# Two transformer layers with self-attention, cross-attention and a gated feed-forward

A Trainium2 kernel in raw Bass, and a series of changes to it. Each change is traced through the code, then its result is given.

The kernel runs `L` = 2 layers over `B` = 4 batch entries, keeping one entry's activations in `X`, and each engine runs its own copy of the loops. Attention handles `G` = 5 groups of four heads: the sync queue stages keys and queries into `KS` and `QS`, which have two halves chosen by group parity, and the tensor engine computes scores twice, once for the row maxima and once for the weights. The negated maxima pass through `MT` into spare rows of `QS`, so the second score product already has them subtracted before `Exp`. The feed-forward runs `FM` = 10 chunks, its weights arriving in two halves of `wff1`. Counting semaphores order the work, among them `bank_ready` and `bank_free` for four PSUM banks, `slot_ready` and `slot_free` for a ring of three more, and `staged`, `max_in` and `wff1_in` for transfers.

## The inputs

The reference program's inputs, by name, type and shape:

~~~text
x: float32 [4, 512, 320]
ctx_768: float32 [4, 1601, 192]
L0_xattn_n1_g: float32 [320]
L0_xattn_n1_b: float32 [320]
L0_xattn_q1: float32 [320, 320]
L0_xattn_k1: float32 [320, 320]
L0_xattn_v1: float32 [320, 320]
L0_xattn_o1_w: float32 [320, 320]
L0_xattn_o1_b: float32 [320]
L0_xattn_n2_g: float32 [320]
L0_xattn_n2_b: float32 [320]
L0_xattn_q2: float32 [320, 320]
L0_xattn_k2: float32 [192, 320]
L0_xattn_v2: float32 [192, 320]
L0_xattn_o2_w: float32 [320, 320]
L0_xattn_o2_b: float32 [320]
L0_xattn_n3_g: float32 [320]
L0_xattn_n3_b: float32 [320]
L0_xattn_ff_w1: float32 [320, 2560]
L0_xattn_ff_b1: float32 [2560]
L0_xattn_ff_w2: float32 [1280, 320]
L0_xattn_ff_b2: float32 [320]
L1_xattn_n1_g: float32 [320]
L1_xattn_n1_b: float32 [320]
L1_xattn_q1: float32 [320, 320]
L1_xattn_k1: float32 [320, 320]
L1_xattn_v1: float32 [320, 320]
L1_xattn_o1_w: float32 [320, 320]
L1_xattn_o1_b: float32 [320]
L1_xattn_n2_g: float32 [320]
L1_xattn_n2_b: float32 [320]
L1_xattn_q2: float32 [320, 320]
L1_xattn_k2: float32 [192, 320]
L1_xattn_v2: float32 [192, 320]
L1_xattn_o2_w: float32 [320, 320]
L1_xattn_o2_b: float32 [320]
L1_xattn_n3_g: float32 [320]
L1_xattn_n3_b: float32 [320]
L1_xattn_ff_w1: float32 [320, 2560]
L1_xattn_ff_b1: float32 [2560]
L1_xattn_ff_w2: float32 [1280, 320]
L1_xattn_ff_b2: float32 [320]
~~~

## The kernel

This version passes the check below. Parts that the changes do not touch are left out, as marked.

~~~python
from contextlib import ExitStack
import concourse.bass as bass
from concourse import mybir
F32 = mybir.dt.float32
F32R = mybir.dt.float32r
ALU = mybir.AluOpType
ACT = mybir.ActivationFunctionType
AX_X = mybir.AxisListType.X
P = 128
B, T, D = 4, 512, 320
L = 2
J, C = 1601, 192
H, DH = 20, 16
F = 4 * D
EPS = 1e-5
HG = 4
G = H // HG
TT = T // P
KC = 3
DC = [(c * P, min(P, D - c * P)) for c in range(KC)]
CC = C // 2
JP = J + 1
JT = (J + P - 1) // P
JN = [(n, min(512, JP - n)) for n in range(0, JP, 512)]
FM = F // P
RING = 3
DRING = 4
QK_RING = 3
class Attn:
    def __init__(self, keys, key_rows, units, pieces, mt_at, stage, slot0, kt0, num0):
        self.keys = keys
        self.kt = len(key_rows)
        self.key_rows = key_rows
        self.units = units
        self.pieces = pieces
        self.turn_at, self.spread_at = ([p[2] for p in pieces].index(kind) for kind in ("turn", "spread"))
        self.mt_at = mt_at
        self.mt_last = mt_at == self.kt - 1
        self.stage = stage
        self.slots = 4 * self.kt + 2
        self.slot0, self.kt0, self.num0 = slot0, kt0, num0
    def turn_slot(self, g):
        if isinstance(g, int) and g == 0:
            return self.slot0
        return g * self.slots + (self.slot0 + 1 - self.slots + 4 * (self.mt_at + 1))
    def bank_at(self, g):
        return g * (2 * len(self.pieces)) + (POS[self.stage] + 2 * len(self.units))
HALF = 802
SELF_UNITS = [(h, (q, q + 1), 0, T) for h in range(HG) for q in range(0, TT, 2)]
CROSS_UNITS = [(h, (q,), n, min(HALF, JP - n)) for h in range(HG) for q in range(TT) for n in (0, HALF)]
SELF_PIECES = [(0, 1, "unit"), (0, 3, "unit"), (0, 4, "turn"), (1, 0, "unit"), (1, 1, "spread"), (1, 3, "unit"),
               (1, 4, "unit"), (2, 1, "unit"), (2, 3, "unit"), (3, 1, "unit")]
CROSS_PIECES = [(0, 3, "turn"), (1, 0, "spread"), (1, 3, "unit"), (1, 4, "unit")]
CROSS_PIECES += [(k, place, "unit") for k in range(2, 12) for place in (1, 3, 4)]
SELF = Attn(T, [P] * TT, SELF_UNITS, SELF_PIECES, 3, "max1", 0, 0, 0)
CROSS = Attn(JP, [min(P, J - k * P) for k in range(JT)], CROSS_UNITS, CROSS_PIECES, 11,
             "max2", G * SELF.slots, G * SELF.kt, G)
assert all(len(a.pieces) == len(a.units) + 2 for a in (SELF, CROSS))
SLOTS = G * (SELF.slots + CROSS.slots)
KTS = G * (SELF.kt + CROSS.kt)
GROUPS = 2 * G
KT_CREDIT = 2 + TT
assert SELF.slots % RING == 0 and CROSS.slots % RING == 0 and SELF.kt0 % 2 == 0 and CROSS.kt0 % 2 == 0
STAGES = [("t1", KC, 1, 0), ("q1", KC, 1, 0), ("k1", KC, 1, 0), ("v1", TT, 1, 3),
# ... lines 65 to 68 left out
POS, COUNT, WIDTH, SKIP = {}, {}, {}, {}
BANKS = 0
for _name, _n, _w, _skip in STAGES:
    POS[_name], COUNT[_name], WIDTH[_name], SKIP[_name] = BANKS, _n, _w, _skip
    BANKS += _n * _w + _skip
assert BANKS % DRING == 0 and all(POS[s] % DRING == 0 for s in ("max1", "max2", "ff1"))
def done(stage, i=None):
    return POS[stage] + (COUNT[stage] if i is None else i + 1) * WIDTH[stage]
def begin(stage, i):
    return POS[stage] + (i + 1) * WIDTH[stage]
def step(stage, i):
    return WIDTH[stage] + (SKIP[stage] if i == COUNT[stage] - 1 else 0)
KEY_JOBS = [(c, n, cols) for n, cols in JN for c in range(KC)]
ROW_JOBS = [(c, 0, T) for c in range(KC)]
QK0 = {"q1": 0, "k1": KC, "q2": 2 * KC, "k2": 3 * KC}
QK_TILES = 3 * KC + len(KEY_JOBS)
assert QK_TILES % QK_RING == 0
STACK = {"q": (0, 1, 0), "k": (0, 0, 1)}
K_ROWS = 3 * DH
Q_ROWS = 64
STAGE_DMAS = 4
STORE_DMAS = 3
SMALL = ["q1", "k1", "v1", "q2"]
def blocks_kernel(nc, x, ctx_in, w, out):
    es = ExitStack()
    with es:
        def sb(name, shape, dt=F32):
            return es.enter_context(nc.sbuf_tensor(name, shape, dt))
        def sem(name):
            return es.enter_context(nc.semaphore(name))
# ... lines 99 to 106 left out
        X = sb("X", [P, TT, D])
        XN = sb("XN", [P, TT, D])
        HN = sb("HN", [P, TT, D])
# ... lines 110 to 113 left out
        CT = sb("CT", [P, JT, C])
        cT_OA = sb("cT_OA", [P, 2 * JP])
        cT = cT_OA[0:CC, :].rearrange("p (c n) -> p c n", c=2)
        OA = cT_OA[:, 0:(G + 1) * T].rearrange("p (g n) -> p g n", g=G + 1)
        V_uT = sb("V_uT", [P, FM * T])
        V = V_uT[:, 0:JT * D].rearrange("p (k n) -> p k n", k=JT)
        uT = V_uT[:, :].rearrange("p (m n) -> p m n", m=FM)
        KS = sb("KS", [P, 2, 2, JP], F32R)
        QS = sb("QS", [P, 2, HG, T], F32R)
        VS = sb("VS", [P, 2, JT, HG, 32])
        ET = sb("ET", [P, 2, HG, T])
        QK = ET[:, :, :, :].rearrange("p a h n -> p (a h) n")
        OU = sb("OU", [P, T])
        RD = sb("RD", [P, TT, HG])
        mx = sb("mx", [P, TT, HG, 2])
        nm = sb("nm", [P, TT, HG])
        MS = sb("MS", [P, TT, 2, 2, 2])
        MT = sb("MT", [2 * HG, T])
# ... lines 132 to 134 left out
        pd = [es.enter_context(nc.psum_tensor(f"pd{i}", [P, 2, 512], F32)) for i in range(DRING // 2)]
        pr = [es.enter_context(nc.psum_tensor(f"pr{i}", [P, 512], F32)) for i in range(RING)]
        po = es.enter_context(nc.psum_tensor("po", [P, 512], F32))
        def bank(pos):
            return pd[(pos % DRING) // 2][:, pos % 2, :]
        def split_tile(q, part, rows, cols):
            return QK[0:rows, 2 * (q % QK_RING) + part, 0:cols]
        scr = {k: nc.dram_tensor("scr_" + k, (H, Q_ROWS if k[0] == "q" else K_ROWS, JP if k == "k2" else T), F32,
# ... lines 143 to 157 left out
        stats_done = sem("stats_done")
        mean_done = sem("mean_done")
        var_done = sem("var_done")
        rstd_done = sem("rstd_done")
        norm_done = sem("norm_done")
        bias_done = sem("bias_done")
        staged = sem("staged")
        vals_staged = sem("vals_staged")
        keys_done = sem("keys_done")
        sums_out = sem("sums_out")
        max_steps = sem("max_steps")
        max_in = sem("max_in")
        gate_done = sem("gate_done")
        x_stored = sem("x_stored")
        passed = sem("passed")
        block = es.enter_context(nc.Block())
        def alone(eng):
            eng.sem_inc(passed, 1)
        def pairs(eng, group):
            with eng.Fori(0, G // 2) as i:
                group(i * 2, 0)
                group(i * 2 + 1, 1)
            group(G - 1, 0)
        W_LOADS = 4 * KC + 2 * HG + 2 + 3 + 6 * KC + 2
# ... lines 182 to 184 left out
        CONSTS = 6
        @block.sync
        def _(sp):
# ... lines 188 to 196 left out
            for par in range(2):
                for pair in range(2):
                    for e in (0, 64):
                        sp.dma_start(KS[e + 3 * DH:e + 3 * DH + 2, par, pair, :].bitcast(F32), ones
                                     ).then_inc(ones_in, 16)
            sp.wait_ge(zeroed, len(cleared))
            for k in ("q1", "q2"):
                for h in (0, H // 2):
# ... lines 205 to 208 left out
            def load_entry(b):
                full = (JT - 1) * P
                sp.dma_start(XN[:, :, :], out[bass.ds(b, 1)].rearrange("b (t p) d -> p (b t) d", p=P)
                             ).then_inc(x_in, 16)
                sp.dma_start(CT[:, 0:JT - 1, :], ctx_in[bass.ds(b, 1), 0:full, :].rearrange(
                    "b (t p) c -> p (b t) c", p=P)).then_inc(ctx_loaded, 16)
                sp.dma_start(CT[0:J - full, JT - 1, :], ctx_in[bass.ds(b, 1), full:J, :].rearrange(
                    "b p c -> (b p) c")).then_inc(ctx_loaded, 16)
            load_entry(0)
            with sp.Fori(0, L) as l:
                def load(dst, src):
                    sp.dma_start(dst, src).then_inc(w_in, 16)
                def layer(name):
                    a = w[name]
                    return a[bass.ds(l, 1)].rearrange(
                        "l " + " ".join("abc"[:len(a.shape) - 1]) + " -> (l a) " + " ".join("bc"[:len(a.shape) - 2]))
# ... lines 225 to 242 left out
                with sp.Fori(0, B) as b:
                    it = l * B + b
                    entry = out[bass.ds(b, 1)].rearrange("b (t p) d -> p (b t) d", p=P)
                    def store(kind, jobs):
                        for i, (c, n0, cols) in enumerate(jobs):
                            q, (r, m) = QK0[kind] + i, DC[c]
                            sp.wait_ge(bank_free, it * BANKS + DRING + done(kind, i))
                            for k, part in enumerate(STACK[kind[0]]):
                                sp.dma_start(scr[kind][r // DH:(r + m) // DH, k * DH:(k + 1) * DH, n0:n0 + cols],
                                             split_tile(q, part, m, cols)).then_inc(stored[q % QK_RING], 16)
                    def wait_stored(tiles):
                        for s in range(QK_RING):
                            n = (tiles - s + QK_RING - 1) // QK_RING
                            sp.wait_ge(stored[s], it * (16 * STORE_DMAS * QK_TILES // QK_RING) + 16 * STORE_DMAS * (1 + n))
                            alone(sp)
                    def attention(a, qs, ks):
                        def group(g, par):
                            if not (isinstance(g, int) and g == 0):
                                sp.wait_ge(slot_ready, it * SLOTS + g * a.slots + (a.slot0 - a.slots + 1))
                            for e in range(2):
                                sp.dma_start(KS[64 * e:64 * e + K_ROWS, par, :, 0:a.keys].bitcast(F32),
                                             ks[bass.ds(g * HG + e, HG // 2, 2), :, :].rearrange("h r n -> r h n")
                                             ).then_inc(staged, 16)
                                sp.dma_start(QS[64 * e:64 * e + Q_ROWS, par, e::2, :].bitcast(F32),
                                             qs[bass.ds(g * HG + e, HG // 2, 2), :, :].rearrange("h r n -> r h n")
                                             ).then_inc(staged, 16)
                            sp.wait_ge(slot_free, it * SLOTS + RING + 1 + a.turn_slot(g))
                            for e in range(2):
                                r = 64 * e + K_ROWS
                                sp.dma_start(QS[r:r + 2, par, e::2, :].bitcast(F32), MT[4 * e:4 * e + 4, :]
                                             ).then_inc(max_in, 16)
                        group(0, 0)
                        with sp.Fori(0, G // 2) as i:
                            group(i * 2 + 1, 1)
                            group(i * 2 + 2, 0)
                    def load_ff1(m, a):
                        for v in range(2):
                            for c, (r, rows) in enumerate(DC):
                                sp.dma_start(wff1[0:rows, a, c, v, :],
                                             w["ff_w1"][bass.ds(l, 1), r:r + rows, bass.ds(m * P + v * F, P)
                                                        ].rearrange("l p n -> (l p) n")).then_inc(wff1_in[a], 16)
                    store("q1", ROW_JOBS)
                    store("k1", ROW_JOBS)
                    wait_stored(QK0["q2"])
                    attention(SELF, scr["q1"], scr["k1"])
                    store("q2", ROW_JOBS)
                    store("k2", KEY_JOBS)
                    wait_stored(QK_TILES)
                    sp.wait_ge(bias_done, it * (3 * TT) + TT)
                    alone(sp)
                    sp.wait_ge(bank_free, it * BANKS + DRING + done("tc"))
                    alone(sp)
                    load_entry((b + 1) % B)
                    for a in range(2):
                        load_ff1(a, a)
                    attention(CROSS, scr["q2"], scr["k2"])
                    with sp.Fori(0, FM // 2 - 1) as i:
                        for a in range(2):
                            m = i * 2 + a
                            sp.wait_ge(bank_ready, it * BANKS + m * 2 + (POS["ff1"] + 2))
                            load_ff1(m + 2, a)
                    sp.wait_ge(bank_free, it * BANKS + DRING + BANKS)
                    sp.dma_start(entry, X[:, :, :]).then_inc(x_stored, 16)
                    sp.wait_ge(x_stored, it * 16 + 32)
                    alone(sp)
            sp.wait_ge(x_in, 16 * (L * B + 1))
            sp.wait_ge(ctx_loaded, 32 * (L * B + 1))
        @block.gpsimd
        def _(pool):
# ... lines 312 to 317 left out
            gp.memset(CT[:, :, :], 1.0).then_inc(consts, 1)
            pool.wait_ge(zeroed, len(cleared))
            gp.affine_select(out=ident[:, :], in_=ident[:, :], compare_op=ALU.not_equal, fill=1.0,
                             base=0, pattern=[[-1, P]], channel_multiplier=1).then_inc(consts, 1)
            of_head = sel[:, :].rearrange("p (a m) -> p a m", a=HG)
            gp.affine_select(out=of_head, in_=of_head, compare_op=ALU.not_equal, fill=1.0,
                             base=-DH, pattern=[[-32, HG], [0, 32]], channel_multiplier=1).then_inc(consts, 1)
            gp.memset(VS[:, :, :, :, DH:DH + 1], 1.0).then_inc(consts, 1)
            with pool.Fori(0, L) as l:
                pool.wait_ge(w_in, l * (16 * W_LOADS) + 16 * W_LOADS)
                alone(pool)
                with pool.Fori(0, B) as b:
# ... lines 330 to 343 left out
                    def attention(a, stage):
                        def stage_values(g, par):
                            pool.wait_ge(keys_done, it * KTS + g * a.kt + (KT_CREDIT + a.kt0 - a.kt))
                            alone(pool)
                            for k in range(0, a.kt, 4):
                                n = min(4, a.kt - k)
                                ins = gp.tensor_copy(VS[:, par, k:k + n, :, 0:DH],
                                                     V[:, k:k + n, bass.ds(g * (HG * DH), HG * DH)].rearrange(
                                                         "p k (h d) -> p k h d", h=HG))
                            ins.then_inc(vals_staged, 1)
                        pool.wait_ge(bank_free, it * BANKS + DRING + done(stage))
                        alone(pool)
                        pairs(pool, stage_values)
# ... lines 357 to 362 left out
        def _(act):
            act.sem_inc(slot_free, RING)
            act.sem_inc(sums_out, 1)
            with act.Fori(0, L) as l:
                act.wait_ge(w_in, l * (16 * W_LOADS) + 16 * W_LOADS)
                with act.Fori(0, B) as b:
                    it = l * B + b
                    def high(kind, jobs, scale):
                        for i, (c, n0, cols) in enumerate(jobs):
                            q, m = QK0[kind] + i, DC[c][1]
                            act.wait_ge(bank_ready, it * BANKS + done(kind, i))
                            act.wait_ge(stored[q % QK_RING], it * (16 * STORE_DMAS * QK_TILES // QK_RING) + 16 * STORE_DMAS * (1 + q // QK_RING))
                            nc.scalar.activation(split_tile(q, 0, m, cols).bitcast(F32R),
                                                 bank(POS[kind] + i)[0:m, 0:cols], ACT.Copy, scale=scale
                                                 ).then_inc(high_ready, 1)
                    def attention(a):
                        def turn(g, r, slot):
                            act.wait_ge(max_in, it * (32 * GROUPS) + g * 32 + 32 * (a.num0 + 1))
                            act.wait_ge(slot_ready, it * SLOTS + slot + 2)
                            nc.scalar.copy(MT[:, :], pr[r % RING][0:2 * HG, :]
                                           ).then_inc(slot_free, 2 if a.mt_last and r else 1)
                        def group(g, par, last=False):
                            r, slot = 1, g * a.slots + (a.slot0 + 1)
                            for k, m in enumerate(a.key_rows):
                                act.wait_ge(keys_done, it * KTS + g * a.kt + (a.kt0 + k + KT_CREDIT - 1))
                                for h in range(HG):
                                    act.wait_ge(slot_ready, it * SLOTS + slot + 2)
                                    skip = k == a.kt - 1 and h == HG - 1 and (last or not a.mt_last)
                                    nc.scalar.activation(ET[0:m, (par * a.kt + k) % 2, h, :], pr[r % RING][0:m, :],
                                                         ACT.Exp).then_inc(slot_free, 2 if skip else 1)
                                    r, slot = r + 1, slot + 1
                                if k == a.mt_at and not last and not a.mt_last:
                                    turn(g + 1, r, slot)
                                    r, slot = r + 1, slot + 1
                            act.wait_ge(keys_done, it * KTS + g * a.kt + (a.kt0 + a.kt + KT_CREDIT))
                            divided = 4 if last else 2 * (a.spread_at + 1)
                            act.wait_ge(bank_free, it * BANKS + a.bank_at(g) + (divided + DRING))
                            nc.scalar.copy(OU[:, :], po[:, :]).then_inc(sums_out, 1)
                            if a.mt_last and not last:
                                turn(g + 1, r, slot)
                        turn(0, 0, a.slot0)
                        with act.Fori(0, G // 2) as i:
                            group(i * 2, 0)
                            group(i * 2 + 1, 1)
                        group(G - 1, 0, last=True)
                    high("q1", ROW_JOBS, DH ** -0.5)
                    high("k1", ROW_JOBS, 1.0)
# ... lines 410 to 413 left out
                    with act.Fori(0, FM // 2) as i:
                        for j in range(2):
                            m = i * 2 + j
                            act.wait_ge(bank_ready, it * BANKS + m * 2 + (POS["ff1"] + 1))
                            act.wait_ge(bank_free, it * BANKS + m * 2 + (POS["ff1"] + DRING - 2))
                            nc.scalar.activation(ET[:, 0, j, :], bank(2 * j), ACT.Gelu,
                                                 bias=b1col[:, 1, bass.ds(m, 1)]).then_inc(gate_done, 1)
        @block.vector
        def _(dve):
            v = nc.vector
            dve.sem_inc(bank_free, DRING)
            with dve.Fori(0, L) as l:
                dve.wait_ge(w_in, l * (16 * W_LOADS) + 16 * W_LOADS)
                alone(dve)
                with dve.Fori(0, B) as b:
                    it = l * B + b
                    def normalise(i):
# ... lines 431 to 442 left out
                        for c, (r, m) in enumerate(DC):
                            dve.wait_ge(bank_ready, it * BANKS + done(stage, c))
                            v.tensor_scalar(hT[0:m, c, :], bank(POS[stage] + c)[0:m, :], gcol[0:m, i, 0, c:c + 1],
                                            gcol[0:m, i, 1, c:c + 1], ALU.mult, ALU.add
                                            ).then_inc(bank_free, step(stage, c))
                    def low(kind, jobs, scale):
                        for i, (c, n0, cols) in enumerate(jobs):
                            q, m = QK0[kind] + i, DC[c][1]
                            dve.wait_ge(high_ready, it * QK_TILES + q + 1)
                            v.scalar_tensor_tensor(split_tile(q, 1, m, cols), bank(POS[kind] + i)[0:m, 0:cols],
                                                   scale, split_tile(q, 0, m, cols), ALU.mult, ALU.subtract
                                                   ).then_inc(bank_free, step(kind, i))
                    def take_values(stage, rows, groups):
                        dve.wait_ge(vals_staged, it * GROUPS + groups + 1)
                        for k, m in enumerate(rows):
                            dve.wait_ge(bank_ready, it * BANKS + done(stage, k))
                            v.tensor_copy(V[0:m, k, :], bank(POS[stage] + k)[0:m, 0:D]
                                          ).then_inc(bank_free, step(stage, k))
                    def attention(a):
                        def reduce(u, at, i):
                            h, qts, n0, cols = a.units[u]
                            dve.wait_ge(bank_ready, it * BANKS + at + (2 * i + 2))
                            both = pd[i % 2]
                            if a is SELF:
                                v.reduce_max(mx[:, qts[0]:qts[0] + 2, h, 0], both[:, :, 0:cols], AX_X
                                             ).then_inc(bank_free, 2)
                            else:
                                v.reduce_max(mx[:, qts[0], h, n0 // HALF:n0 // HALF + 1],
                                             both[:, :, :].rearrange("p a n -> p (a n)")[:, 0:cols], AX_X
                                             ).then_inc(bank_free, 2)
                        def minus_maxima(g, end):
                            dve.wait_ge(bank_free, it * BANKS + end + DRING)
                            by_parity = nm[:, :, :].rearrange("p t (b e) -> p t e b", e=2)
                            v.tensor_reduce(nm[:, :, :], mx[:, :, :, 0:1 if a is SELF else 2], AX_X, ALU.max,
                                            negate=True).then_inc(max_steps, 1)
                            dve.wait_ge(max_steps, it * (3 * GROUPS) + g * 3 + (3 * a.num0 + 1))
                            v.tensor_copy(MS[:, :, :, 0, :].bitcast(F32R), by_parity).then_inc(max_steps, 1)
                            dve.wait_ge(max_steps, it * (3 * GROUPS) + g * 3 + (3 * a.num0 + 2))
                            v.tensor_tensor(MS[:, :, :, 1, :], by_parity, MS[:, :, :, 0, :], ALU.subtract
                                            ).then_inc(max_steps, 1)
                        def invert(at, i):
                            dve.wait_ge(bank_ready, it * BANKS + at + (2 * i + 2))
                            v.reciprocal(RD[:, :, :].rearrange("p t h -> p (t h)"), pd[i % 2][:, 0, 0:TT * HG]
                                         ).then_inc(bank_free, 2)
                        def divide(g, at, i):
                            dve.wait_ge(bank_ready, it * BANKS + at + (2 * i + 2))
                            dst = OA[:, G, :] if g is G else OA[:, bass.ds(g, 1), :].rearrange("p g n -> p (g n)")
                            v.tensor_tensor(dst, pd[i % 2][:, 0, :], OU[:, :], ALU.mult).then_inc(bank_free, 2)
                        for u in range(len(a.units)):
                            reduce(u, POS[a.stage], u)
                        minus_maxima(0, done(a.stage, len(a.units) - 1))
                        with dve.Fori(0, G - 1) as g:
                            at, u = a.bank_at(g), 0
                            for i, (_, _, kind) in enumerate(a.pieces):
                                if kind == "turn":
                                    invert(at, i)
                                elif kind == "spread":
                                    divide(g, at, i)
                                else:
                                    reduce(u, at, i)
                                    u += 1
                            minus_maxima(g + 1, at + 2 * len(a.pieces))
                        for g in (G - 1, G):
                            at = a.bank_at(G - 1) + 4 * (g - (G - 1))
                            invert(at, 0)
                            divide(g, at, 1)
                    def add_to_x(stage, biases):
                        for t in range(TT):
                            dve.wait_ge(bias_done, it * (3 * TT) + TT * biases + t + 1)
                            dve.wait_ge(bank_ready, it * BANKS + done(stage, t))
                            v.tensor_tensor(X[:, t, :], bank(POS[stage] + t)[:, 0:D], X[:, t, :], ALU.add
                                            ).then_inc(bank_free, step(stage, t))
                        dve.wait_ge(bank_free, it * BANKS + DRING + done(stage))
                        alone(dve)
# ... lines 517 to 525 left out
                    for c in range(2):
                        for i, (n0, cols) in enumerate(JN):
                            j = c * len(JN) + i
                            dve.wait_ge(bank_ready, it * BANKS + done("tc", j))
                            if n0 + cols > J:
                                v.tensor_copy(cT[:, c, J:JP], bank(POS["tc"] + j)[0:CC, J - 1 - n0:J - n0])
# ... lines 532 to 539 left out
                    with dve.Fori(0, FM // 2) as i:
                        for j in range(2):
                            m = i * 2 + j
                            dve.wait_ge(bank_ready, it * BANKS + m * 2 + (POS["ff1"] + 2))
                            dve.wait_ge(gate_done, it * FM + m + 1)
                            v.scalar_tensor_tensor(uT[:, bass.ds(m, 1), :].rearrange("p m n -> p (m n)"),
                                                   bank(2 * j + 1), b1col[:, 0, bass.ds(m, 1)], ET[:, 0, j, :],
# ... lines 547 to 549 left out
        def _(pe):
            mm = nc.tensor.matmul
            pe.sem_inc(keys_done, KT_CREDIT)
            pe.sem_inc(slot_ready, 1)
            pe.wait_ge(zeroed, len(cleared))
            pe.wait_ge(consts, CONSTS)
            pe.wait_ge(ones_in, 16 * 12)
            with pe.Fori(0, L) as l:
                pe.wait_ge(w_in, l * (16 * W_LOADS) + 16 * W_LOADS)
                alone(pe)
                with pe.Fori(0, B) as b:
                    it = l * B + b
                    def turn_norm(i):
                        stage = f"t{i + 1}"
                        for c, (r, m) in enumerate(DC):
                            pe.wait_ge(bank_free, it * BANKS + begin(stage, c))
                            alone(pe)
                            for t in range(TT):
                                if c == 0:
                                    pe.wait_ge(norm_done, it * (3 * TT) + TT * i + t + 1)
                                ins = nc.tensor.transpose(bank(POS[stage] + c)[0:m, t * P:(t + 1) * P],
                                                          HN[:, t, r:r + m], ident[:, :])
                            ins.then_inc(bank_ready, step(stage, c))
                    def project(kind):
                        for c, (r, m) in enumerate(DC):
                            pe.wait_ge(bank_free, it * BANKS + begin(kind, c))
                            for k in range(KC):
                                ins = mm(bank(POS[kind] + c)[0:m, :], wsq[kind][:, k, r:r + m], hT[:, k, :],
                                         start=k == 0, stop=k == KC - 1)
                            ins.then_inc(bank_ready, step(kind, c))
                    def attention(a):
                        def unit(par, u, at, i):
                            h, qts, n0, cols = a.units[u]
                            pe.wait_ge(bank_free, it * BANKS + at + (2 * i + 2))
                            if a is SELF:
                                parts = [(q, j, 0, cols) for j, q in enumerate(qts)]
                            else:
                                parts = [(qts[0], 0, n0, 512), (qts[0], 1, n0 + 512, cols - 512)]
                            for q, j, n, width in parts:
                                ins = mm(pd[i % 2][:, j, 0:width], QS[:, par, h, q * P:(q + 1) * P],
                                         KS[:, par, h // 2, n:n + width], start=True, stop=True)
                            ins.then_inc(bank_ready, 2)
                        def turn_max(g, r, slot):
                            pe.wait_ge(slot_free, it * SLOTS + slot + 1)
                            pe.wait_ge(max_steps, it * (3 * GROUPS) + g * 3 + 3 * (a.num0 + 1))
                            for q in range(TT):
                                ins = mm(pr[r % RING][0:2 * HG, q * P:(q + 1) * P],
                                         MS[:, q, :, :, :].rearrange("p e a b -> p (e a b)"), ident[:, :],
                                         start=True, stop=True)
                            ins.then_inc(slot_ready, 2 if a.mt_last and r else 1)
                        def weigh(g, par, k, last):
                            m = a.key_rows[k]
                            for h in range(HG):
                                n = 4 * (k + 1) + (1 if k > a.mt_at and not last else 0)
                                if h == 0:
                                    pe.wait_ge(slot_free, it * SLOTS + g * a.slots + (a.slot0 + 1 + n + RING))
                                ins = mm(po[32 * h:32 * h + 32, :], VS[0:m, par, k, h, :],
                                         ET[0:m, (par * a.kt + k) % 2, h, :], start=k == 0, stop=k == a.kt - 1)
                            ins.then_inc(keys_done, 1)
                        def turn_divisors(g, at, i):
                            pe.wait_ge(sums_out, it * GROUPS + g + (a.num0 + 1))
                            pe.wait_ge(bank_free, it * BANKS + at + (2 * i + 2))
                            for q in range(TT):
                                ins = mm(pd[i % 2][:, 0, q * HG:(q + 1) * HG], OU[:, q * P:(q + 1) * P], sel[:, ::32],
                                         start=True, stop=True)
                            ins.then_inc(bank_ready, 2)
                        def spread_reciprocals(at, turn_at, i):
                            pe.wait_ge(bank_free, it * BANKS + at + max(2 * turn_at + 2 + DRING, 2 * i + 2))
                            for q in range(TT):
                                for h in range(HG):
                                    ins = mm(pd[i % 2][32 * h:32 * h + 32, 0, q * P:(q + 1) * P],
                                             RD[:, q, h:h + 1].to_broadcast([P, 32]), ident[:, :],
                                             start=True, stop=True)
                            ins.then_inc(bank_ready, 2)
                        def group(g, par, last=False):
                            r, slot = 1, g * a.slots + (a.slot0 + 1)
                            at = a.bank_at(g)
                            nxt = g + 1
                            def pieces(k, place):
                                for i, (at_k, at_place, kind) in enumerate(a.pieces):
                                    if (at_k, at_place) != (k, place):
                                        continue
                                    if kind == "turn":
                                        turn_divisors(g, at, 0 if last else i)
                                    elif kind == "spread":
                                        spread_reciprocals(at, 0 if last else a.turn_at, 1 if last else i)
                                    elif not last:
                                        u = [p[2] for p in a.pieces[:i]].count("unit")
                                        if u == 0:
                                            pe.wait_ge(staged, it * (16 * STAGE_DMAS * GROUPS)
                                                       + nxt * (16 * STAGE_DMAS) + 16 * STAGE_DMAS * (a.num0 + 1))
                                        unit(1 - par, u, at, i)
                            pe.wait_ge(max_in, it * (32 * GROUPS) + g * 32 + 32 * (a.num0 + 2))
                            for k, m in enumerate(a.key_rows):
                                for h in range(HG):
                                    pe.wait_ge(slot_free, it * SLOTS + slot + 1)
                                    skip = k == a.kt - 1 and h == HG - 1 and (last or not a.mt_last)
                                    mm(pr[r % RING][0:m, :], KS[:, par, h // 2, k * P:k * P + m], QS[:, par, h, :],
                                       start=True, stop=True).then_inc(slot_ready, 2 if skip else 1)
                                    r, slot = r + 1, slot + 1
                                    pieces(k, h)
                                if k == 1:
                                    pe.wait_ge(vals_staged, it * GROUPS + g + (a.num0 + 2))
                                if k:
                                    weigh(g, par, k - 1, last)
                                pieces(k, 4)
                                if k == a.mt_at and not last and not a.mt_last:
                                    turn_max(nxt, r, slot)
                                    r, slot = r + 1, slot + 1
                            weigh(g, par, a.kt - 1, last)
                            if a.mt_last and not last:
                                turn_max(nxt, r, slot)
                            if last:
                                turn_divisors(G, at + 4, 0)
                                spread_reciprocals(at + 4, 0, 1)
                        pe.wait_ge(staged, it * (16 * STAGE_DMAS * GROUPS) + 16 * STAGE_DMAS * (a.num0 + 1))
                        for u in range(len(a.units)):
                            unit(0, u, POS[a.stage], u)
                        turn_max(0, 0, a.slot0)
                        with pe.Fori(0, G // 2) as i:
                            group(i * 2, 0)
                            group(i * 2 + 1, 1)
                        group(G - 1, 0, last=True)
                    def project_out(kind):
                        pe.wait_ge(bank_free, it * BANKS + (DRING + POS[kind]))
                        for t in range(TT):
                            pe.wait_ge(bank_free, it * BANKS + begin(kind, t))
                            for g in range(G):
                                ins = mm(bank(POS[kind] + t)[:, 0:D], OA[:, g + 1, t * P:(t + 1) * P], wo[kind][:, g, :],
                                         start=g == 0, stop=g == G - 1)
                            ins.then_inc(bank_ready, step(kind, t))
                    turn_norm(0)
                    pe.wait_ge(bank_free, it * BANKS + (DRING + done("t1")))
                    project("q1")
                    project("k1")
                    for t in range(TT):
                        pe.wait_ge(bank_free, it * BANKS + begin("v1", t))
                        for k in range(KC):
                            ins = mm(bank(POS["v1"] + t)[:, 0:D], hT[:, k, t * P:(t + 1) * P], wsq["v1"][:, k, :],
                                     start=k == 0, stop=k == KC - 1)
                        ins.then_inc(bank_ready, step("v1", t))
                    attention(SELF)
                    project_out("o1")
# ... lines 693 to 696 left out
                    for c in range(2):
                        for i, (n0, cols) in enumerate(JN):
                            j = c * len(JN) + i
                            pe.wait_ge(bank_free, it * BANKS + begin("tc", j))
                            for k in range(n0 // P, min(JT, n0 // P + 4)):
                                m = CROSS.key_rows[k]
                                ins = nc.tensor.transpose(bank(POS["tc"] + j)[0:CC, k * P - n0:k * P - n0 + m],
                                                          CT[0:m, k, c * CC:(c + 1) * CC], ident[0:m, 0:m])
                            ins.then_inc(bank_ready, step("tc", j))
                    pe.wait_ge(bank_free, it * BANKS + (DRING + done("tc")))
                    for j, (c, n0, cols) in enumerate(KEY_JOBS):
                        r, m = DC[c]
                        pe.wait_ge(bank_free, it * BANKS + begin("k2", j))
                        for k in range(2):
                            ins = mm(bank(POS["k2"] + j)[0:m, 0:cols], wctx["k2"][:, k, r:r + m],
                                     cT[:, k, n0:n0 + cols], start=k == 0, stop=k == 1)
                        ins.then_inc(bank_ready, step("k2", j))
                    for j, m in enumerate(CROSS.key_rows):
                        pe.wait_ge(bank_free, it * BANKS + begin("v2", j))
                        for k in range(2):
                            ins = mm(bank(POS["v2"] + j)[0:m, 0:D], cT[:, k, j * P:j * P + m], wctx["v2"][:, k, :],
                                     start=k == 0, stop=k == 1)
                        ins.then_inc(bank_ready, step("v2", j))
                    attention(CROSS)
                    project_out("o2")
# ... lines 722 to 724 left out
                    with pe.Fori(0, FM // 2) as i:
                        for j in range(2):
                            m = i * 2 + j
                            pe.wait_ge(wff1_in[j], it * (16 * 2 * KC * (FM // 2)) + i * (16 * 2 * KC) + 16 * 2 * KC)
                            pe.wait_ge(bank_free, it * BANKS + m * 2 + (POS["ff1"] + 2))
                            for side in (1, 0):
                                for k in range(KC):
                                    ins = mm(bank(2 * j + 1 - side), wff1[:, j, k, side, :], hT[:, k, :],
                                             start=k == 0, stop=k == KC - 1)
                                ins.then_inc(bank_ready, 1)
                    pe.wait_ge(bank_free, it * BANKS + (DRING + done("ff1")))
                    for t in range(TT):
                        pe.wait_ge(bank_free, it * BANKS + begin("ff2", t))
# ... lines 738 to 741 left out
_W = ["n1_g", "n1_b", "q1", "k1", "v1", "o1_w", "o1_b", "n2_g", "n2_b", "q2", "k2", "v2", "o2_w", "o2_b",
      "n3_g", "n3_b", "ff_w1", "ff_b1", "ff_w2", "ff_b2"]
def kernel(**inputs):
# ... lines 745 to 753 left out
    aps = {name: nc.dram_tensor(name, a.shape, mybir.dt.from_np(a.dtype), kind="ExternalInput").ap()
           for name, a in arrays.items()}
    out = nc.dram_tensor("out_dram", (B, T, D), F32, kind="ExternalOutput").ap()
# ... lines 757 to 759 left out
~~~

## The check

Each version is built for the chip and then run in the instruction-level simulator with its race detector on. The run must end, and the outputs must be finite and agree with the reference within bounds. A version can fail by a data race (a PSUM bank conflict among them), a semaphore race, a deadlock, NaN or inf, wrong values, a read of memory that it has not written, or a refusal by the build. The simulator fills memory that was never written with NaN and refuses most reads of bytes that still belong to an earlier tile.

## Change 1, to the kernel above

This one passes the check and is taken as given; some later changes start from it.

~~~diff
--- before.py
+++ after.py
@@ -589,6 +589,12 @@
                                 ins = mm(pd[i % 2][:, j, 0:width], QS[:, par, h, q * P:(q + 1) * P],
                                          KS[:, par, h // 2, n:n + width], start=True, stop=True)
                             ins.then_inc(bank_ready, 2)
+                        def wait_staged(g, u):
+                            for e in range(2):
+                                if u == e * len(a.units) // 2:
+                                    pe.wait_ge(staged[e], it * (16 * STAGE_DMAS * GROUPS) + g * (16 * STAGE_DMAS)
+                                               + 16 * STAGE_DMAS * (a.num0 + 1))
+                                    alone(pe)
                         def turn_max(g, r, slot):
                             pe.wait_ge(slot_free, it * SLOTS + slot + 1)
                             pe.wait_ge(max_steps, it * (3 * GROUPS) + g * 3 + 3 * (a.num0 + 1))
~~~

## Change 2, on top of change 1

~~~diff
--- before.py
+++ after.py
@@ -39,15 +39,12 @@
         self.stage = stage
         self.slots = 4 * self.kt + 2
         self.slot0, self.kt0, self.num0 = slot0, kt0, num0
-    def turn_slot(self, g):
-        if isinstance(g, int) and g == 0:
-            return self.slot0
-        return g * self.slots + (self.slot0 + 1 - self.slots + 4 * (self.mt_at + 1))
     def bank_at(self, g):
         return g * (2 * len(self.pieces)) + (POS[self.stage] + 2 * len(self.units))
 HALF = 802
-SELF_UNITS = [(h, (q, q + 1), 0, T) for h in range(HG) for q in range(0, TT, 2)]
-CROSS_UNITS = [(h, (q,), n, min(HALF, JP - n)) for h in range(HG) for q in range(TT) for n in (0, HALF)]
+HEADS = (0, 2, 1, 3)
+SELF_UNITS = [(h, (q, q + 1), 0, T) for h in HEADS for q in range(0, TT, 2)]
+CROSS_UNITS = [(h, (q,), n, min(HALF, JP - n)) for h in HEADS for q in range(TT) for n in (0, HALF)]
 SELF_PIECES = [(0, 1, "unit"), (0, 3, "unit"), (0, 4, "turn"), (1, 0, "unit"), (1, 1, "spread"), (1, 3, "unit"),
                (1, 4, "unit"), (2, 1, "unit"), (2, 3, "unit"), (3, 1, "unit")]
 CROSS_PIECES = [(0, 3, "turn"), (1, 0, "spread"), (1, 3, "unit"), (1, 4, "unit")]
@@ -86,7 +83,7 @@
 STACK = {"q": (0, 1, 0), "k": (0, 0, 1)}
 K_ROWS = 3 * DH
 Q_ROWS = 64
-STAGE_DMAS = 4
+STAGE_DMAS = 2
 STORE_DMAS = 3
 SMALL = ["q1", "k1", "v1", "q2"]
 def blocks_kernel(nc, x, ctx_in, w, out):
@@ -161,7 +158,7 @@
         rstd_done = sem("rstd_done")
         norm_done = sem("norm_done")
         bias_done = sem("bias_done")
-        staged = sem("staged")
+        staged = [sem(f"staged{i}") for i in range(2)]
         vals_staged = sem("vals_staged")
         keys_done = sem("keys_done")
         sums_out = sem("sums_out")
@@ -262,15 +259,10 @@
                             for e in range(2):
                                 sp.dma_start(KS[64 * e:64 * e + K_ROWS, par, :, 0:a.keys].bitcast(F32),
                                              ks[bass.ds(g * HG + e, HG // 2, 2), :, :].rearrange("h r n -> r h n")
-                                             ).then_inc(staged, 16)
+                                             ).then_inc(staged[e], 16)
                                 sp.dma_start(QS[64 * e:64 * e + Q_ROWS, par, e::2, :].bitcast(F32),
                                              qs[bass.ds(g * HG + e, HG // 2, 2), :, :].rearrange("h r n -> r h n")
-                                             ).then_inc(staged, 16)
-                            sp.wait_ge(slot_free, it * SLOTS + RING + 1 + a.turn_slot(g))
-                            for e in range(2):
-                                r = 64 * e + K_ROWS
-                                sp.dma_start(QS[r:r + 2, par, e::2, :].bitcast(F32), MT[4 * e:4 * e + 4, :]
-                                             ).then_inc(max_in, 16)
+                                             ).then_inc(staged[e], 16)
                         group(0, 0)
                         with sp.Fori(0, G // 2) as i:
                             group(i * 2 + 1, 1)
@@ -376,11 +368,17 @@
                                                  bank(POS[kind] + i)[0:m, 0:cols], ACT.Copy, scale=scale
                                                  ).then_inc(high_ready, 1)
                     def attention(a):
-                        def turn(g, r, slot):
+                        def turn(g, par, r, slot):
                             act.wait_ge(max_in, it * (32 * GROUPS) + g * 32 + 32 * (a.num0 + 1))
                             act.wait_ge(slot_ready, it * SLOTS + slot + 2)
                             nc.scalar.copy(MT[:, :], pr[r % RING][0:2 * HG, :]
                                            ).then_inc(slot_free, 2 if a.mt_last and r else 1)
+                            act.wait_ge(slot_free, it * SLOTS + slot + (RING + 1))
+                            alone(act)
+                            for e in range(2):
+                                row = 64 * e + K_ROWS
+                                act.dma_start(QS[row:row + 2, par, e::2, :].bitcast(F32), MT[4 * e:4 * e + 4, :]
+                                              ).then_inc(max_in, 16)
                         def group(g, par, last=False):
                             r, slot = 1, g * a.slots + (a.slot0 + 1)
                             for k, m in enumerate(a.key_rows):
@@ -392,15 +390,15 @@
                                                          ACT.Exp).then_inc(slot_free, 2 if skip else 1)
                                     r, slot = r + 1, slot + 1
                                 if k == a.mt_at and not last and not a.mt_last:
-                                    turn(g + 1, r, slot)
+                                    turn(g + 1, 1 - par, r, slot)
                                     r, slot = r + 1, slot + 1
                             act.wait_ge(keys_done, it * KTS + g * a.kt + (a.kt0 + a.kt + KT_CREDIT))
                             divided = 4 if last else 2 * (a.spread_at + 1)
                             act.wait_ge(bank_free, it * BANKS + a.bank_at(g) + (divided + DRING))
                             nc.scalar.copy(OU[:, :], po[:, :]).then_inc(sums_out, 1)
                             if a.mt_last and not last:
-                                turn(g + 1, r, slot)
-                        turn(0, 0, a.slot0)
+                                turn(g + 1, 1 - par, r, slot)
+                        turn(0, 0, 0, a.slot0)
                         with act.Fori(0, G // 2) as i:
                             group(i * 2, 0)
                             group(i * 2 + 1, 1)
@@ -641,9 +639,7 @@
                                         spread_reciprocals(at, 0 if last else a.turn_at, 1 if last else i)
                                     elif not last:
                                         u = [p[2] for p in a.pieces[:i]].count("unit")
-                                        if u == 0:
-                                            pe.wait_ge(staged, it * (16 * STAGE_DMAS * GROUPS)
-                                                       + nxt * (16 * STAGE_DMAS) + 16 * STAGE_DMAS * (a.num0 + 1))
+                                        wait_staged(nxt, u)
                                         unit(1 - par, u, at, i)
                             pe.wait_ge(max_in, it * (32 * GROUPS) + g * 32 + 32 * (a.num0 + 2))
                             for k, m in enumerate(a.key_rows):
@@ -668,8 +664,8 @@
                             if last:
                                 turn_divisors(G, at + 4, 0)
                                 spread_reciprocals(at + 4, 0, 1)
-                        pe.wait_ge(staged, it * (16 * STAGE_DMAS * GROUPS) + 16 * STAGE_DMAS * (a.num0 + 1))
                         for u in range(len(a.units)):
+                            wait_staged(0, u)
                             unit(0, u, POS[a.stage], u)
                         turn_max(0, 0, a.slot0)
                         with pe.Fori(0, G // 2) as i:
~~~

The change splits `staged` by head parity, reorders units by `HEADS`, and moves the copies of `MT` into `QS` from the sync queue to the scalar queue. Two things are to be checked: whether every row of `KS` and `QS` a `unit` matmul reads has landed by its `wait_staged`, and whether each `staged[e]` threshold can be met only by the intended group's transfers.

A unit matmul takes `KS[:, par, h // 2, n:n + width]`, all 128 partitions. Rows 64 to 111 are written by the `e` = 1 transfer, which posts to `staged[1]`. `SELF_UNITS` has 8 units, so `staged[1]` is first awaited at `u` = 4, and units 0 to 3 read those rows with nothing ordering them behind the write. That is one fault, but the wait on `staged[0]` in `wait_staged(0, 0)` stands ahead of the first such matmul and is met first.

Group 0 posts 2 × 16 = 32 to `staged[0]`, the awaited value. The diff removes the sync queue's wait on `slot_free`, leaving group 1 behind `slot_ready` at 18 + (0 - 18 + 1) = 1, which `pe.sem_inc(slot_ready, 1)` already gives. Its two `e` = 0 transfers therefore add 32 more to `staged[0]`. The Trainium skill's "DMA: Bandwidth & Descriptors" states that transfers in flight on one semaphore can fill each other's counts. The value 32 can appear while group 0's bytes are missing, and unit 0 then reads unfinished `KS` and `QS`.

Verdict: it fails with a semaphore race.

Result: the version failed with a semaphore race.

~~~text
SemaphoreRace: PE (I-3995) waits for semaphore $123 staged0 >= 32, which can be met by SP (I-232) (incremented it to 16), SP (I-233) (incremented it to 32) and also by SP (I-260) (incremented it to 48), SP (I-265) (incremented it to 64): on hardware the wait may pass after either.
~~~

## Change 3, to the kernel above

~~~diff
--- before.py
+++ after.py
@@ -72,6 +72,7 @@
     POS[_name], COUNT[_name], WIDTH[_name], SKIP[_name] = BANKS, _n, _w, _skip
     BANKS += _n * _w + _skip
 assert BANKS % DRING == 0 and all(POS[s] % DRING == 0 for s in ("max1", "max2", "ff1"))
+UNIT_PLACES = {0: (), 1: (3,), 2: (1, 4), 3: (0, 2, 4), 4: (0, 1, 3, 4)}
 def done(stage, i=None):
     return POS[stage] + (COUNT[stage] if i is None else i + 1) * WIDTH[stage]
 def begin(stage, i):
@@ -275,12 +276,6 @@
                         with sp.Fori(0, G // 2) as i:
                             group(i * 2 + 1, 1)
                             group(i * 2 + 2, 0)
-                    def load_ff1(m, a):
-                        for v in range(2):
-                            for c, (r, rows) in enumerate(DC):
-                                sp.dma_start(wff1[0:rows, a, c, v, :],
-                                             w["ff_w1"][bass.ds(l, 1), r:r + rows, bass.ds(m * P + v * F, P)
-                                                        ].rearrange("l p n -> (l p) n")).then_inc(wff1_in[a], 16)
                     store("q1", ROW_JOBS)
                     store("k1", ROW_JOBS)
                     wait_stored(QK0["q2"])
@@ -293,14 +288,16 @@
                     sp.wait_ge(bank_free, it * BANKS + DRING + done("tc"))
                     alone(sp)
                     load_entry((b + 1) % B)
-                    for a in range(2):
-                        load_ff1(a, a)
                     attention(CROSS, scr["q2"], scr["k2"])
-                    with sp.Fori(0, FM // 2 - 1) as i:
+                    with sp.Fori(0, FM // 2) as i:
                         for a in range(2):
                             m = i * 2 + a
-                            sp.wait_ge(bank_ready, it * BANKS + m * 2 + (POS["ff1"] + 2))
-                            load_ff1(m + 2, a)
+                            sp.wait_ge(bank_ready, it * BANKS + m * 2 + (POS["ff1"] - 2))
+                            for v in range(2):
+                                for c, (r, rows) in enumerate(DC):
+                                    sp.dma_start(wff1[0:rows, a, c, v, :],
+                                                 w["ff_w1"][bass.ds(l, 1), r:r + rows, bass.ds(m * P + v * F, P)
+                                                            ].rearrange("l p n -> (l p) n")).then_inc(wff1_in[a], 16)
                     sp.wait_ge(bank_free, it * BANKS + DRING + BANKS)
                     sp.dma_start(entry, X[:, :, :]).then_inc(x_stored, 16)
                     sp.wait_ge(x_stored, it * 16 + 32)
~~~

The change drops the early `load_ff1` calls and issues every `wff1` load from one loop after cross attention, gated on `bank_ready`; it also adds a `UNIT_PLACES` table. Two things are to be checked: whether `bank_ready` reaches each load's threshold without matmuls that need that load, and whether the matmuls reading a half of `wff1` finish before it is overwritten.

Chunk `m` of the `ff1` loop posts `bank_ready` once per `side`, ending at `POS["ff1"]` + 2m + 2. The load for `m` waits for `POS["ff1"]` + 2m - 2. For `m` = 0 and 1 this is at most `POS["ff1"]`, the sum of the earlier stages' posts, and the printed lines read `wff1` only in the loop behind them. For `m` = 2 to 9 it is the value at which chunk m - 2 ends, and the chunks up to it need no load after m - 2. No wait closes a circle.

Chunks m - 2 and m share half `a`. The posts ride on the matmuls, which the Trainium skill's "TensorE: Matmul & The Clock Gate" says complete in program order, so both sides of chunk m - 2 are done before the overwrite. For `m` = 0 and 1 the threshold exceeds `it * BANKS`, past chunks 8 and 9 of the previous entry. A load posts 6 × 16 = 96; five per half make 480, matching `16 * 2 * KC * (FM // 2)`, with one load at a time on each `wff1_in[a]`. `UNIT_PLACES` emits no instruction.

Verdict: it passes the check.

Result: the version passed the check.

## Change 4, on top of change 1

~~~diff
--- before.py
+++ after.py
@@ -39,15 +39,12 @@
         self.stage = stage
         self.slots = 4 * self.kt + 2
         self.slot0, self.kt0, self.num0 = slot0, kt0, num0
-    def turn_slot(self, g):
-        if isinstance(g, int) and g == 0:
-            return self.slot0
-        return g * self.slots + (self.slot0 + 1 - self.slots + 4 * (self.mt_at + 1))
     def bank_at(self, g):
         return g * (2 * len(self.pieces)) + (POS[self.stage] + 2 * len(self.units))
 HALF = 802
-SELF_UNITS = [(h, (q, q + 1), 0, T) for h in range(HG) for q in range(0, TT, 2)]
-CROSS_UNITS = [(h, (q,), n, min(HALF, JP - n)) for h in range(HG) for q in range(TT) for n in (0, HALF)]
+HEADS = (0, 2, 1, 3)
+SELF_UNITS = [(h, (q, q + 1), 0, T) for h in HEADS for q in range(0, TT, 2)]
+CROSS_UNITS = [(h, (q,), n, min(HALF, JP - n)) for h in HEADS for q in range(TT) for n in (0, HALF)]
 SELF_PIECES = [(0, 1, "unit"), (0, 3, "unit"), (0, 4, "turn"), (1, 0, "unit"), (1, 1, "spread"), (1, 3, "unit"),
                (1, 4, "unit"), (2, 1, "unit"), (2, 3, "unit"), (3, 1, "unit")]
 CROSS_PIECES = [(0, 3, "turn"), (1, 0, "spread"), (1, 3, "unit"), (1, 4, "unit")]
@@ -86,7 +83,7 @@
 STACK = {"q": (0, 1, 0), "k": (0, 0, 1)}
 K_ROWS = 3 * DH
 Q_ROWS = 64
-STAGE_DMAS = 4
+STAGE_DMAS = 2
 STORE_DMAS = 3
 SMALL = ["q1", "k1", "v1", "q2"]
 def blocks_kernel(nc, x, ctx_in, w, out):
@@ -161,7 +158,7 @@
         rstd_done = sem("rstd_done")
         norm_done = sem("norm_done")
         bias_done = sem("bias_done")
-        staged = sem("staged")
+        staged = [sem(f"staged{i}") for i in range(2)]
         vals_staged = sem("vals_staged")
         keys_done = sem("keys_done")
         sums_out = sem("sums_out")
@@ -262,15 +259,10 @@
                             for e in range(2):
                                 sp.dma_start(KS[64 * e:64 * e + K_ROWS, par, :, 0:a.keys].bitcast(F32),
                                              ks[bass.ds(g * HG + e, HG // 2, 2), :, :].rearrange("h r n -> r h n")
-                                             ).then_inc(staged, 16)
+                                             ).then_inc(staged[par], 16)
                                 sp.dma_start(QS[64 * e:64 * e + Q_ROWS, par, e::2, :].bitcast(F32),
                                              qs[bass.ds(g * HG + e, HG // 2, 2), :, :].rearrange("h r n -> r h n")
-                                             ).then_inc(staged, 16)
-                            sp.wait_ge(slot_free, it * SLOTS + RING + 1 + a.turn_slot(g))
-                            for e in range(2):
-                                r = 64 * e + K_ROWS
-                                sp.dma_start(QS[r:r + 2, par, e::2, :].bitcast(F32), MT[4 * e:4 * e + 4, :]
-                                             ).then_inc(max_in, 16)
+                                             ).then_inc(staged[par], 16)
                         group(0, 0)
                         with sp.Fori(0, G // 2) as i:
                             group(i * 2 + 1, 1)
@@ -376,11 +368,17 @@
                                                  bank(POS[kind] + i)[0:m, 0:cols], ACT.Copy, scale=scale
                                                  ).then_inc(high_ready, 1)
                     def attention(a):
-                        def turn(g, r, slot):
+                        def turn(g, par, r, slot):
                             act.wait_ge(max_in, it * (32 * GROUPS) + g * 32 + 32 * (a.num0 + 1))
                             act.wait_ge(slot_ready, it * SLOTS + slot + 2)
                             nc.scalar.copy(MT[:, :], pr[r % RING][0:2 * HG, :]
                                            ).then_inc(slot_free, 2 if a.mt_last and r else 1)
+                            act.wait_ge(slot_free, it * SLOTS + slot + (RING + 1))
+                            alone(act)
+                            for e in range(2):
+                                row = 64 * e + K_ROWS
+                                act.dma_start(QS[row:row + 2, par, e::2, :].bitcast(F32), MT[4 * e:4 * e + 4, :]
+                                              ).then_inc(max_in, 16)
                         def group(g, par, last=False):
                             r, slot = 1, g * a.slots + (a.slot0 + 1)
                             for k, m in enumerate(a.key_rows):
@@ -392,15 +390,15 @@
                                                          ACT.Exp).then_inc(slot_free, 2 if skip else 1)
                                     r, slot = r + 1, slot + 1
                                 if k == a.mt_at and not last and not a.mt_last:
-                                    turn(g + 1, r, slot)
+                                    turn(g + 1, 1 - par, r, slot)
                                     r, slot = r + 1, slot + 1
                             act.wait_ge(keys_done, it * KTS + g * a.kt + (a.kt0 + a.kt + KT_CREDIT))
                             divided = 4 if last else 2 * (a.spread_at + 1)
                             act.wait_ge(bank_free, it * BANKS + a.bank_at(g) + (divided + DRING))
                             nc.scalar.copy(OU[:, :], po[:, :]).then_inc(sums_out, 1)
                             if a.mt_last and not last:
-                                turn(g + 1, r, slot)
-                        turn(0, 0, a.slot0)
+                                turn(g + 1, 1 - par, r, slot)
+                        turn(0, 0, 0, a.slot0)
                         with act.Fori(0, G // 2) as i:
                             group(i * 2, 0)
                             group(i * 2 + 1, 1)
@@ -641,9 +639,7 @@
                                         spread_reciprocals(at, 0 if last else a.turn_at, 1 if last else i)
                                     elif not last:
                                         u = [p[2] for p in a.pieces[:i]].count("unit")
-                                        if u == 0:
-                                            pe.wait_ge(staged, it * (16 * STAGE_DMAS * GROUPS)
-                                                       + nxt * (16 * STAGE_DMAS) + 16 * STAGE_DMAS * (a.num0 + 1))
+                                        wait_staged(nxt, u)
                                         unit(1 - par, u, at, i)
                             pe.wait_ge(max_in, it * (32 * GROUPS) + g * 32 + 32 * (a.num0 + 2))
                             for k, m in enumerate(a.key_rows):
@@ -668,8 +664,8 @@
                             if last:
                                 turn_divisors(G, at + 4, 0)
                                 spread_reciprocals(at + 4, 0, 1)
-                        pe.wait_ge(staged, it * (16 * STAGE_DMAS * GROUPS) + 16 * STAGE_DMAS * (a.num0 + 1))
                         for u in range(len(a.units)):
+                            wait_staged(0, u)
                             unit(0, u, POS[a.stage], u)
                         turn_max(0, 0, a.slot0)
                         with pe.Fori(0, G // 2) as i:
~~~

The change makes `staged` two semaphores incremented by group parity, reorders units by `HEADS`, calls `wait_staged` before units, and moves the `MT` to `QS` copies to the scalar queue. Two things are to be checked: whether the totals posted to `staged[par]` reach and match the thresholds awaited on `staged[e]`, and whether each `max_in` transfer writes `QS` only after that group's staging and units.

Group 0 has `par` = 0, so its four transfers, `KS` and `QS` for both `e`, all post to `staged[0]`: 4 × 16 = 64. `STAGE_DMAS` is 2, so `wait_staged(0, 0)` awaits 32. No wait separates the four `sp.dma_start` calls. The Trainium skill's "DMA: Bandwidth & Descriptors" says transfers in flight on one semaphore can fill each other's counts. Any two of the four, or parts of all, make 32, and unit 0 can read `KS` and `QS` before they land.

The totals also disagree: self-attention posts 128 to `staged[1]`, from groups 1 and 3, while group 4 awaits 4 × 32 + 32 = 160. That fault lies groups later, so the wait at group 0 is met first.

The `max_in` transfers follow `turn_max`, hence group 0's units and waits. Its `QS` rows 112 and 113 are staged under `staged[0]`, where 32 proves nothing about them, and `staged[1]` at 32 counts only group 1. The `max_in` write to those rows is unordered against staging too.

Verdict: it fails with a semaphore race.

Result: the version failed with a semaphore race.

~~~text
SemaphoreRace: PE (I-3995) waits for semaphore $123 staged0 >= 32, which can be met by SP (I-232) (incremented it to 16), SP (I-233) (incremented it to 32) and also by SP (I-234) (incremented it to 48), SP (I-235) (incremented it to 64): on hardware the wait may pass after either.
~~~
